# A change to a kernel

A Trainium2 kernel in raw Bass. Each change is traced through the code before it is run; then its result is given, and at the end why.

## The inputs

From the reference program:

~~~python
kernel_name = 'mk_flamingo_gated_d2_seqx_r8_74b1d4'
~~~

The reference program's inputs, by name, type and shape:

~~~text
x: float32 [4, 256, 256]
itok_BxS_13_99985: int32 [4, 256]
ctx_2048: float32 [4, 256, 256]
g_xattn: float32 [2]
g_ffn: float32 [2]
L0_ffn_w_gate: float32 [1024, 256]
L0_ffn_w_up: float32 [1024, 256]
L0_ffn_w_down: float32 [256, 1024]
L1_xattn_Wq: float32 [256, 2048]
L1_xattn_Wk: float32 [256, 2048]
L1_xattn_Wv: float32 [256, 2048]
L1_xattn_Wo: float32 [2048, 256]
L1_ffn_gate_w: float32 [32, 256]
L1_ffn_gate_bias: float32 [32]
L1_ffn_fc1_w: float32 [128, 256]
L1_ffn_fc2_w: float32 [256, 128]
L1_ffn_w1: float32 [32, 128, 128]
L1_ffn_w2: float32 [32, 128, 128]
L1_ffn_shared_up_w: float32 [512, 256]
L1_ffn_shared_down_w: float32 [256, 512]
~~~

## The kernel

This version passes the check below. Parts that the changes do not touch are left out, as marked.

~~~python
import concourse.bass as bass
from concourse import mybir
from contextlib import ExitStack
def flamingo_two_layer_kernel(nc, x, ids, ctx_t, g_xattn, g_ffn, w_gate_t, w_up_t, w_down_t,
                              w_blocks, w_tail, gate_w_t, gate_bias, fc1_t, fc2_t, ident_in, had_in, cw_scratch, k_scratch, v_scratch, out, batches):
    F32, F32R, BF16, I32 = mybir.dt.float32, mybir.dt.float32r, mybir.dt.bfloat16, mybir.dt.int32
    ALU, ACT, AX = mybir.AluOpType, mybir.ActivationFunctionType, mybir.AxisListType
    P = 128
    T, D = x.shape
    NB = batches
    S = T // NB
    NT = T // P
    DC = D // P
    NG = 2
    GN = NT // NG
    GT = T // NG
    GB = NB // NG
    INTER = w_gate_t.shape[1]
    IC = INTER // P
    NH = 4 * w_blocks.shape[1]
    NU = NG * NH
    E = gate_w_t.shape[1]
    NGRP, TOPG = 4, 2
    EG = E // NGRP
    SI = 4 * P
    SC = SI // P
    NI = NG * E
    LN_EPS, Q_EPS = 1e-5, 1e-5
    ROUTED_SCALE = 2.5
    TOK_PER_EXPERT = 12500 // NB
    ROUND = 12582912.0
    RSQRT_GUESS = float(0x5F3759DF - 2**31)
    QK_SCALE = float(P) ** -0.5
    W_COUNT = float(INTER * D)
    CW_LEAST = 1e-30
    ctx = ExitStack()
    with ctx:
        def sb(name, shape, dt=F32, where=None):
            return (where or ctx).enter_context(nc.sbuf_tensor(name, shape, dt))
        def sem(name):
            return ctx.enter_context(nc.semaphore(name))
# ... lines 42 to 54 left out
        ln_t = sb("ln_t", [P, NT])
        ln_i = sb("ln_i", [P, NT], I32)
        nmax = sb("nmax", [P, GB, 2])
        esum = sb("esum", [P, GB, 2])
        rsum = sb("rsum", [P, GB, 2])
        fc1_raw = sb("fc1_raw", [P, DC, P])
        fc1_hi = sb("fc1_hi", [P, DC, P], F32R)
        fc1_lo = sb("fc1_lo", [P, DC, P], F32R)
        fc2 = sb("fc2", [P, D])
        gw_raw = sb("gw_raw", [P, DC, E])
        gw_hi = sb("gw_hi", [P, DC, E], F32R)
        gw_lo = sb("gw_lo", [P, DC, E], F32R)
        gbias = sb("gbias", [P, E])
        before = sb("before", [P, NGRP, NGRP])
        cwT = [sb(f"cwT{g}", [P, P]) for g in range(NG)]
        early = ExitStack()
        cT_hi = sb("cT_hi", [P, DC, NB * S], F32R, early)
        cT_lo = sb("cT_lo", [P, DC, NB * S], F32R, early)
        kv_w_hi = [sb(f"kv_w_hi{i}", [P, 4 * D], F32R, early) for i in range(2)]
# ... lines 74 to 77 left out
        def head_weights(q, where):
            wq_hi[q] = sb(f"wq_hi{q}", [P, 4 * D], F32R, where)
            wq_lo[q] = sb(f"wq_lo{q}", [P, 4 * D], F32R, where)
            wo_hi[q] = sb(f"wo_hi{q}", [P, 4 * D], F32R, where)
            wo_lo[q] = sb(f"wo_lo{q}", [P, 4 * D], F32R, where)
        head_weights(1, early)
        region = ExitStack()
# ... lines 85 to 121 left out
        region = ExitStack()
# ... lines 123 to 137 left out
        region = ExitStack()
        def keep(*tensors):
            for t in tensors:
                n = 1
                for d in t.shape[1:]:
                    n *= d
                sb("under_" + t.name, [P, n], F32, region)
# ... lines 145 to 171 left out
        cwv = sb("cwv", [P, GN * E], F32, router)
        cwy = sb("cwy", [P, GN * E], F32, router)
        cwt = sb("cwt", [P, GN * E], F32, router)
        router.close()
        keep(wo_hi[0], wo_lo[0])
        e_r = [sb(f"e_r{i}", [P, GT], F32, region) for i in range(2)]
        e_hi = [sb(f"e_hi{i}", [P, GT], F32R, region) for i in range(3)]
        e_lo = [sb(f"e_lo{i}", [P, GT], F32R, region) for i in range(3)]
        e_sq = [sb(f"e_sq{i}", [P, GT], F32, region) for i in range(2)]
        yl = [sb(f"yl{g}", [P, GT], F32, region) for g in range(NG)]
        ex_hi, ex_lo = [None] * 2, [None] * 2
        ex_hi[0] = sb("ex_hi0", [P, 4 * D], F32R, region)
        ex_lo[0] = sb("ex_lo0", [P, 4 * D], F32R, region)
        for q in (2, 3):
            keep(wq_hi[q], wq_lo[q], wo_hi[q], wo_lo[q])
        xl_hi[1] = sb("xl_hi1", [P, GT], F32R, region)
        xl_lo[1] = sb("xl_lo1", [P, GT], F32R, region)
        ex_hi[1] = sb("ex_hi1", [P, 4 * D], F32R, region)
        ex_lo[1] = sb("ex_lo1", [P, 4 * D], F32R, region)
        e_hi.append(sb("e_hi3", [P, GT], F32R, region))
        e_lo.append(sb("e_lo3", [P, GT], F32R, region))
        region.close()
        ps = ctx.enter_context(nc.psum_tensor("ps", [P, 8, 512], F32))
        ld_const, ld_had, ld_ids, ld_gates = sem("ld_const"), sem("ld_had"), sem("ld_ids"), sem("ld_gates")
        ld_ctx = [sem(f"ld_ctx{g}") for g in range(NG)]
        ld_x = [sem(f"ld_x{g}") for g in range(NG)]
        ld_w = [sem(f"ld_w{i}") for i in range(3)]
        ld_small = sem("ld_small")
        ld_blk = [sem(f"ld_blk{i}") for i in range(2)]
        ld_k = [sem(f"ld_k{i}") for i in range(2)]
        ld_v = [sem(f"ld_v{i}") for i in range(2)]
# ... lines 203 to 238 left out
            sem("su_filled"), sem("su_relu"), sem("su_hi_done"), sem("su_taken"), sem("s_done"))
        sd_added = sem("sd_added")
        ln_counted, ln_ready = sem("ln_counted"), sem("ln_ready")
        sc_done, sbias_done, gtop_done, masked_done, left_done, wsel_done, wden_done = (
            sem("sc_done"), sem("sbias_done"), sem("gtop_done"), sem("masked_done"), sem("left_done"), sem("wsel_done"), sem("wden_done"))
        cw_ready, cwT_filled, cwT_done = sem("cw_ready"), sem("cwT_filled"), sem("cwT_done")
        up_filled, root_done, e_hi_done, e_sq_done, down_done = (
            sem("up_filled"), sem("root_done"), sem("e_hi_done"), sem("e_sq_done"), sem("down_done"))
        low_by_pool, low_by_dve = sem("low_by_pool"), sem("low_by_dve")
        yl_done, y4_filled, y4_taken = sem("yl_done"), sem("y4_filled"), sem("y4_taken")
        block = ctx.enter_context(nc.Block())
        Q_BANK, S_BANK, P_BANK, O_BANK, Y_BANK = [0, 1], [2, 3], [4, 5], 1, [6, 7]
        Y0_PAIR = [6, 0, 2, 6, 0, 2, 6, 0]
        UP_BANK = [2, 3, 4, 5]
        BLOCKS = [("K", 0), ("V", 0), ("K", 1), ("V", 1), ("K", 2), ("Q", 0), ("K", 3), ("O", 0), ("V", 2), ("Q", 1), ("V", 3),
                  ("O", 1), ("V", 0), ("Q", 2), ("K", 1), ("O", 2), ("V", 1), ("Q", 3), ("K", 2), ("V", 2), ("O", 3),
                  ("K", 3), ("V", 3), ("S", 0), ("D", 0)] + [("E", q) for q in range(E // 4)]
        STEP_OF_BLOCK = {0: 10, 1: 11, 2: 12, 3: 13, 4: 14, 5: 15, 7: 16, 8: 17, 9: 18, 11: 19, 12: 20, 13: 21, 15: 22,
                         22: 23, 24: 24, 27: 25, 30: 26, 31: 27}
        UNIT_OF_BLOCK = {0: 28, 4: 29, 6: 30, 9: 31, 10: 32}
        LOW_UNIT_OF_BLOCK = {1: 28, 4: 29, 6: 30, 9: 31, 10: 32}
        TASK_IN_STEP = {"m11": ("M", 0), "e11": ("M", 1), "e22": ("N", 0), "m23": ("N", 1), "e23": ("L", 0), "m24": ("X", 0),
                        "e24": ("U", 0), "m25": ("U", 1), "e25": ("U", 2), "m26": ("U", 3), "e30": ("C", 0)}
        TASK_IN_UNIT = {6: ("N", 0), 8: ("N", 1), 10: ("L", 0), 11: ("X", 0), 13: ("U", 0), 15: ("U", 1), 17: ("U", 2), 19: ("U", 3),
                        23: ("C", 0)}
        SHARED_DOWN = {3: (0, 0), 4: (0, 1), 5: (0, 2), 9: (0, 3), 61: (1, 0), 62: (1, 1), 63: (1, 2)}
        def result_at(n):
            return (0, slice(0, D)) if n == NT - 1 else (Y_BANK[n % GN // 2], slice(n % 2 * D, (n % 2 + 1) * D))
        def low_on_pool(i):
            return i in (1, 3, 6, 8, 10, 12, 27, 29, 31) if i < E else i % 3 == 1
        def lows(i, on_pool):
            return sum(low_on_pool(k) == on_pool for k in range(i + 1))
        UNITS, SLOT, SLOT_ENDS = [], {}, {}
# ... lines 272 to 278 left out
        NF = len(UNITS)
        FILLS = {"s0": 3, "s1": 1, "a11": 1, "y2": 1, "y6": 4, "u0": 2, "g1": 1, "u1": 3, "f0": 3, "g2": 1, "f1": 2, "d4": 0, "d5": 1, "c6": 1, "d6": 2}
        FRONT_UNITS = sum(FILLS.values())
# ... lines 282 to 284 left out
        FILL_AT = {}
        for key, n in FILLS.items():
            FILL_AT[key] = range(sum(map(len, FILL_AT.values())), sum(map(len, FILL_AT.values())) + n)
        def fills(key):
            return FILL_AT.get(key, ())
        def fill_bank(k):
            if k in FILL_AT["y2"] or k in FILL_AT["y6"]:
                return 4 + k % 2
            if k < FRONT_UNITS:
                return k % 2
            key = slots[k - FRONT_UNITS]
            return 5 if key == "e0" else 1 if key[0] == "m" else 0
        def units_of(u, what):
            g, quad = u // NH, u % NH // 4
            return [k for k, (kind, q, n, half, j) in enumerate(UNITS)
                    if kind == what and q == quad and half == g and (kind == "V" or n == u % 4)]
        def is_raw(u, what):
            return units_of(u, what)[0] < FRONT_UNITS
        def raws(u, what):
            return sum(is_raw(v, what) for v in range(u + 1))
        def stores_into(b, k):
            return sum(1 if i < FRONT_UNITS else 2 for i in range(b, k + 1, 4))
        STAGES = [("G", 0), ("U", 0), ("H", 2), ("C", 3), ("F", 1), ("D", 3)]
        FFN = [("Q", 0)]
# ... lines 309 to 346 left out
        def _(sp):
            def load_context(g):
                s = slice(g * GT, (g + 1) * GT)
                sp.dma_start(cT_raw[:, :, s], ctx_t[:, s].rearrange("(c p) n -> p c n", p=P)).then_inc(ld_ctx[g], 16)
            def load_block(j):
                kind, quad = BLOCKS[j]
                if j >= 2:
                    sp.wait_ge(blk_done, j - 1)
                src = w_blocks["KVQO".index(kind), quad] if kind in "KVQO" else w_tail["SDE".index(kind) + quad]
                sp.dma_start(blk_raw[j % 2][:, :], src).then_inc(ld_blk[j % 2], 16)
# ... lines 357 to 363 left out
            sp.dma_start(ids_col[:, :], ids.rearrange("(n p) -> p n", p=P),
                         allow_slow_non_contiguous=True).then_inc(ld_ids, 16)
            sp.dma_start(gl[:, 0:2], g_xattn.rearrange("(a t) -> a t", a=1).broadcast_to([P, 2])).then_inc(ld_gates, 16)
            sp.dma_start(gl[:, 2:4], g_ffn.rearrange("(a t) -> a t", a=1).broadcast_to([P, 2])).then_inc(ld_gates, 16)
# ... lines 368 to 373 left out
            sp.dma_start(gw_raw[:, :, :], gate_w_t.rearrange("(c p) n -> p c n", p=P)).then_inc(ld_small, 16)
            sp.dma_start(fc2[:, :], fc2_t).then_inc(ld_small, 16)
            sp.dma_start(gbias[:, :], gate_bias.rearrange("(a t) -> a t", a=1).broadcast_to([P, E])).then_inc(ld_small, 16)
            def store(key):
# ... lines 378 to 430 left out
            def store_weights(g):
                sp.wait_ge(cwT_done, g + 1)
                for j in range(GN):
                    sp.dma_start(scratch[:, g, j, :], cwT[g][j * E:(j + 1) * E, :]).then_inc(cw_stored, 16)
                sp.wait_ge(cw_stored, 16 * GN * (g + 1))
            def load_row(i):
                g, e = i // E, i % E
                if i >= 4:
                    sp.wait_ge(root_done, i - 3)
                sp.dma_start(cw_row[i % 4][:, :], cw_scratch[e:e + 1, g * GT:(g + 1) * GT].broadcast_to([P, GT])).then_inc(ld_cw[i % 4], 16)
# ... lines 441 to 452 left out
                        load_row(i)
            def store_out(g, n0, n1):
                t0, t1 = g * GN + n0, g * GN + n1
                sp.wait_ge(y4_taken, t1)
                sp.dma_start(out[t0 * P:t1 * P, :].rearrange("(n p) d -> p n d", p=P), xr[:, t0:t1, :]).then_inc(out_stored, 16)
            for i in range(4, NI):
                if i == E:
                    store_weights(1)
                load_row(i)
                if i - 4 in UNIT_OF_BLOCK and UNIT_OF_BLOCK[i - 4] + 1 < len(BLOCKS):
                    load_block(UNIT_OF_BLOCK[i - 4] + 1)
                if i == E + 14:
                    store_out(0, 0, GN)
            store_out(1, 0, 2)
            store_out(1, 2, 3)
            store_out(1, 3, GN)
            sp.wait_ge(out_stored, 16 * 4)
        @block.gpsimd
        def _(pool):
            steps = [0]
            def own(ins):
                steps[0] += 1
                ins.then_inc(pool_step, 1)
                pool.wait_ge(pool_step, steps[0])
            nc.gpsimd.memset(ones[:, :], 1.0).then_inc(set_up, 1)
            def block_low(j):
                pool.wait_ge(blk_hi_done, j + 1)
                hi, lo = block_parts(j)
                nc.gpsimd.tensor_tensor(lo[:, :], blk_raw[j % 2][:, :], hi[:, :].bitcast(F32), ALU.subtract).then_inc(blk_done, 1)
            def key_low(u):
                if u < NU and is_raw(u, "K"):
                    pool.wait_ge(k_hi_done, raws(u, "K"))
                    k = k_hl[u % 2]
                    nc.gpsimd.tensor_tensor(k[:, 1, :], k[:, 1, :].bitcast(F32), k[:, 0, :].bitcast(F32), ALU.subtract).then_inc(k_done, 1)
            def value_low(u):
                if u < NU and is_raw(u, "V"):
                    pool.wait_ge(v_hi_done, raws(u, "V"))
                    v = v_hl[u % 2]
                    nc.gpsimd.tensor_tensor(v[:, 1, :], v[:, 1, :].bitcast(F32), v[:, 0, :].bitcast(F32), ALU.subtract).then_inc(v_done, 1)
            pool.wait_ge(blk_hi_done, 1)
            for n in range(4):
# ... lines 494 to 500 left out
            for i in range(3):
# ... lines 502 to 505 left out
                own(nc.gpsimd.tensor_scalar(wraw[i][:, :], wraw[i][:, :], ROUND + 1.0, ROUND - 1.0, ALU.min, ALU.max))
                nc.gpsimd.tensor_scalar(wq8[i][:, :], wraw[i][:, :], -ROUND, 1.0, ALU.add, ALU.mult).then_inc(w_ternary, 1)
            nc.gpsimd.memset(before[:, :, :], 0.0).then_inc(set_up, 1)
            pool.wait_ge(set_up, 2)
            for a in range(1, NGRP):
                last = nc.gpsimd.memset(before[:, a, 0:a], 1.0)
            last.then_inc(set_up, 1)
            pool.wait_ge(ld_small, 64)
            nc.gpsimd.tensor_copy(gw_hi[:, :, :], gw_raw[:, :, :])
            own(nc.gpsimd.tensor_copy(fc1_hi[:, :, :], fc1_raw[:, :, :]))
            nc.gpsimd.tensor_tensor(gw_lo[:, :, :], gw_raw[:, :, :], gw_hi[:, :, :].bitcast(F32), ALU.subtract)
            nc.gpsimd.tensor_tensor(fc1_lo[:, :, :], fc1_raw[:, :, :], fc1_hi[:, :, :].bitcast(F32), ALU.subtract).then_inc(small_split, 1)
            pool.wait_ge(scales_ready, 1)
            block_low(2)
            block_low(3)
            for n in range(NT):
                pool.wait_ge(inner_done, n + 1)
                if n:
                    pool.wait_ge(fly_done, n)
                half = INTER // 2
                src = inner[:, n % 2, :]
                nc.gpsimd.tensor_tensor(fly[:, 0:half], src[:, 0:half], src[:, half:INTER], ALU.add)
                nc.gpsimd.tensor_tensor(fly[:, half:INTER], src[:, 0:half], src[:, half:INTER], ALU.subtract).then_inc(fly_step, 1)
                pool.wait_ge(fly_step, n + 1)
                f = fly[:, :].rearrange("p (a two c) -> p a two c", a=2, two=2)
                d = src.rearrange("p (a two c) -> p a two c", a=2, two=2)
                nc.gpsimd.tensor_tensor(d[:, :, 0], f[:, :, 0], f[:, :, 1], ALU.add)
                nc.gpsimd.tensor_tensor(d[:, :, 1], f[:, :, 0], f[:, :, 1], ALU.subtract).then_inc(fly_done, 1)
                if n == 0:
                    block_low(4)
# ... lines 536 to 547 left out
            def normalise(u, b):
                pool.wait_ge(rsum_done, GB * u + b + 1)
                nc.gpsimd.tensor_tensor(probs[:, b, :, :], probs[:, b, :, :],
                                        rsum[:, b, :].unsqueeze(2).to_broadcast([P, 2, S]), ALU.mult).then_inc(probs_done, 1)
            def shared_low(n):
                pool.wait_ge(su_taken, n + 1)
                nc.gpsimd.tensor_tensor(s_lo[:, n % SC, :], s_sq[:, n % 2, :], s_hi[:, n % SC, :].bitcast(F32), ALU.subtract)\
                    .then_inc(s_done, 1)
            G = nc.gpsimd
            def newton(v, y, t):
                own(G.tensor_tensor(t, y, y, ALU.mult))
                own(G.tensor_tensor(t, t, v, ALU.mult))
                own(G.tensor_scalar(t, t, 0.5, -1.5, ALU.mult, ALU.add))
                return G.tensor_tensor(y, t, y, ALU.mult)
            def norm_factors(g, n):
                c = slice(g * GN, (g + 1) * GN)
                v, y, t = ln_v[:, c], ln_y[:, c], ln_t[:, c]
                pool.wait_ge(ln_counted, n)
                own(G.tensor_scalar(v, mv[:, c, 1], LN_EPS, None, ALU.add))
                own(G.tensor_scalar(y.bitcast(I32), v.bitcast(I32), -0.5, RSQRT_GUESS, ALU.mult, ALU.add))
                own(newton(v, y, t))
                own(newton(v, y, t))
                newton(v, y, t).then_inc(ln_ready, 1)
            def biased(g):
                pool.wait_ge(sc_done, g + 1)
                G.tensor_tensor(sbias[:, :, :], sc[:, :, :], gbias[:, :].unsqueeze(1).to_broadcast([P, GN, E]), ALU.add)\
                    .then_inc(sbias_done, 1)
# ... lines 575 to 590 left out
                def per_group(m):
                    return m[:, :, :].rearrange("p n q -> p (n q)").unsqueeze(2).to_broadcast([P, GN * NGRP, EG])
                def by_group(m):
                    return m[:, :, :].rearrange("p n (q k) -> p (n q) k", k=EG)
# ... lines 595 to 597 left out
            def choose(g):
                pool.wait_ge(left_done, g + 1)
                own(G.tensor_tensor(sel[:, :, :], masked[:, :, :], left[:, :, :], ALU.subtract))
                own(G.tensor_scalar(sel[:, :, :], sel[:, :, :], 0.0, None, ALU.is_gt))
                G.tensor_tensor(wsel[:, :, :], sel[:, :, :], sc[:, :, :], ALU.mult).then_inc(wsel_done, 1)
            def roots_begin(g):
                pool.wait_ge(wden_done, g + 1)
                own(G.tensor_tensor(cw[:, :, :], wsel[:, :, :], wden[:, :].unsqueeze(2).to_broadcast([P, GN, E]), ALU.mult))
                own(G.tensor_scalar(cwv[:, :], cw_flat, CW_LEAST, None, ALU.max))
                own(G.tensor_scalar(cwy[:, :].bitcast(I32), cwv[:, :].bitcast(I32), -0.5, RSQRT_GUESS, ALU.mult, ALU.add))
            def roots_step():
                own(newton(cwv[:, :], cwy[:, :], cwt[:, :]))
            def roots_end():
                G.tensor_tensor(cw_flat, cw_flat, cwy[:, :], ALU.mult).then_inc(cw_ready, 1)
# ... lines 612 to 644 left out
            def expert_low(i):
                if i >= NI or not low_on_pool(i):
                    return
                pool.wait_ge(e_sq_done, i + 1)
                if i == 3:
                    pool.wait_ge(y2_filled, 2 * NG)
                if i >= 4:
                    pool.wait_ge(down_done, i - 3)
                nc.gpsimd.tensor_tensor(e_lo[i % 4][:, :], e_sq[i % 2][:, :], e_hi[i % 4][:, :].bitcast(F32), ALU.subtract)\
                    .then_inc(low_by_pool, 1)
# ... lines 655 to 679 left out
        def _(act):
            def norm_hi(k, g, bank):
                act.wait_ge(hT_filled, k * NG + g + 1)
                nc.scalar.activation(hT_hi[:, :, g * GT:(g + 1) * GT], ps[:, bank:bank + 2, :], ACT.Copy).then_inc(hT_hi_done, 1)
            def block_high(j):
                act.wait_ge(ld_blk[j % 2], 16 * (j // 2 + 1))
                if j in SLOT:
                    earlier = [m for m in SLOT if m < j and SLOT[m] == SLOT[j]]
                    if earlier:
                        act.wait_ge(kv_filled, SLOT_ENDS[earlier[-1]])
                elif BLOCKS[j][0] == "S":
                    act.wait_ge(kv_filled, NF)
                elif j >= UNIT_OF_BLOCK[0]:
                    act.wait_ge(y2_filled, 4)
                nc.scalar.activation(block_parts(j)[0][:, :], blk_raw[j % 2][:, :], ACT.Copy).then_inc(blk_hi_done, 1)
            def take(key):
                for k in fills(key):
                    act.wait_ge(kv_filled, k + 1)
                    if k >= 4:
                        act.wait_ge(kv_stored[k % 4], 16 * stores_into(k % 4, k - 1))
                    if k < FRONT_UNITS:
                        nc.scalar.activation(kv_out[k % 4][:, :].bitcast(F32), ps[:, fill_bank(k), :], ACT.Copy).then_inc(kv_taken, 1)
                    else:
                        nc.scalar.activation(kv_hi[k % 4][:, :], ps[:, fill_bank(k), :], ACT.Copy).then_inc(kv_hi_done, 1)
# ... lines 704 to 714 left out
            def sum_weight(i):
                act.wait_ge(ld_w[i], 16)
                return nc.scalar.activation(wq8[i][:, :], wraw[i][:, :], ACT.Abs, accum_out=wsum[:, i:i + 1])
            def first_expert(g):
                act.wait_ge(a_filled, NB * g + 1)
                nc.scalar.activation(a_sel[:, g, :, :], ps[:, 2:4, :], ACT.Copy).then_inc(a_first_copied, 1)
# ... lines 721 to 730 left out
            for g in range(NG):
# ... lines 732 to 737 left out
                act.wait_ge(z_ready, g + 1)
                nc.scalar.activation(z_hi[:, g, :, :], a_sel[:, g, :, :], ACT.Copy).then_inc(z_hi_done, 1)
            take("y2")
            take("y6")
            block_high(2)
            def tokens_back(g):
                act.wait_ge(q1T_filled, g + 1)
                b = pair_of["Q", g]
                nc.scalar.activation(qT[:, g, :, :], ps[:, b:b + 2, :], ACT.Copy, bias=-ROUND).then_inc(q1T_done, 1)
            def key_high(u):
                if u < NU and is_raw(u, "K"):
                    act.wait_ge(ld_k[u % 2], 16 * (u // 2 + 1))
                    nc.scalar.activation(k_hl[u % 2][:, 0, :], k_hl[u % 2][:, 1, :].bitcast(F32), ACT.Copy).then_inc(k_hi_done, 1)
            def value_high(u):
                if u < NU and is_raw(u, "V"):
                    act.wait_ge(ld_v[u % 2], 16 * (u // 2 + 1))
                    nc.scalar.activation(v_hl[u % 2][:, 0, :], v_hl[u % 2][:, 1, :].bitcast(F32), ACT.Copy).then_inc(v_hi_done, 1)
            def query_high(u):
                act.wait_ge(q_filled, u + 1)
                nc.scalar.activation(qT_hi[u % 2][:, :], ps[:, Q_BANK[u == 1], :], ACT.Copy, scale=QK_SCALE).then_inc(q_hi_done, 1)
            tokens_back(0)
            for i in range(NT + 3):
# ... lines 760 to 770 left out
                if 0 <= i - 3 < NT:
                    act.wait_ge(q2T_filled, i - 2)
                    b = pair_of["C", i - 3]
                    nc.scalar.activation(q2T[:, :, :], ps[:, b:b + 2, :], ACT.Copy, bias=-ROUND).then_inc(q2T_done, 1)
                if 0 <= i - 1 < NT:
                    act.wait_ge(fT_filled, i)
                    b = pair_of["F", i - 1]
                    nc.scalar.activation(fT_hi[:, :, :], ps[:, b:b + 2, :], ACT.Copy).then_inc(fT_hi_done, 1)
                if i == 1:
                    take("f0")
# ... lines 781 to 807 left out
            def exponent(u, b):
                act.wait_ge(max_done, GB * u + b + 1)
                for t in range(2):
                    last = nc.scalar.activation(probs[:, b, t, :], ps[:, S_BANK[b], t * S:(t + 1) * S], ACT.Exp,
                                                bias=nmax[:, b, t:t + 1], accum_out=esum[:, b, t:t + 1])
                last.then_inc(exp_done, 1)
            def probs_high(u, b):
                act.wait_ge(p_filled, GB * u + b + 1)
                nc.scalar.activation(pT_hi[:, b, :, :].rearrange("p k q -> p (k q)"), ps[:, P_BANK[b], :], ACT.Copy).then_inc(p_hi_done, 1)
            def output_high(u):
                act.wait_ge(o_filled, u + 1)
                nc.scalar.activation(oT_hi[u % 2][:, :], ps[:, O_BANK, :], ACT.Copy).then_inc(o_hi_done, 1)
            def norm_chunk_high(g, c, bank, n):
                act.wait_ge(hT_filled, n)
                nc.scalar.activation(hT_hi[:, c, g * GT:(g + 1) * GT], ps[:, bank, :], ACT.Copy).then_inc(hT_hi_done, 1)
            def logits_exp(g, bank):
                act.wait_ge(logit_filled, g + 1)
                nc.scalar.activation(sc[:, :, :].rearrange("p n e -> p (n e)"), ps[:, bank, 0:GN * E], ACT.Exp, scale=-1.0)\
                    .then_inc(logit_exp, 1)
            def latent_high(g, bank):
                act.wait_ge(xl_filled, g + 1)
                if g == 0:
                    for b in range(4):
                        act.wait_ge(kv_stored[b], 16 * stores_into(b, NF - 1))
                nc.scalar.activation(xl_hi[g][:, :], ps[:, bank, :], ACT.Copy).then_inc(xl_hi_done, 1)
            def shared_high(n):
                act.wait_ge(su_relu, n + 1)
                if n >= SC:
                    act.wait_ge(sd_added, GN)
                nc.scalar.activation(s_hi[:, n % SC, :], s_sq[:, n % 2, :], ACT.Square).then_inc(su_hi_done, 1)
                nc.scalar.activation(s_sq[:, n % 2, :], s_sq[:, n % 2, :], ACT.Square).then_inc(su_taken, 1)
            def weights_back(g, bank):
                act.wait_ge(cwT_filled, g + 1)
                nc.scalar.activation(cwT[g][:, :], ps[:, bank, 0:P], ACT.Copy).then_inc(cwT_done, 1)
            def take_task(g, task, bank):
                kind, n = task
                if kind == "M":
                    norm_chunk_high(1, n, bank, 2 * NG + n)
                elif kind == "N":
                    norm_chunk_high(g, n, bank, 2 * NG + 2 + 2 * g + n)
                elif kind == "L":
                    logits_exp(g, bank)
                elif kind == "X":
                    latent_high(g, bank)
                elif kind == "C":
                    weights_back(g, bank)
# ... lines 854 to 878 left out
            def expert_square(i):
# ... lines 880 to 888 left out
                if i >= 2 and low_on_pool(i - 2):
                    act.wait_ge(low_by_pool, lows(i - 2, True))
                nc.scalar.activation(e_sq[i % 2][:, :], e_r[i % 2][:, :], ACT.Square).then_inc(e_sq_done, 1)
            for i in range(3):
                expert_square(i)
            for i in range(NI):
                expert_square(i + 3)
                if i in TASK_IN_UNIT:
                    take_task(1, TASK_IN_UNIT[i], 1)
                if i in (15, 17, 19, 21):
                    shared_high(SC + (i - 15) // 2)
                if i == E + 1:
                    act.wait_ge(down_done, E)
                    nc.scalar.activation(yl[0][:, :], ps[:, 0, :], ACT.Copy).then_inc(yl_done, 2)
                if i in UNIT_OF_BLOCK:
                    block_high(UNIT_OF_BLOCK[i])
            act.wait_ge(down_done, NI)
            for half in range(2):
                s = slice(half * 2 * P, (half + 1) * 2 * P)
                nc.scalar.activation(yl[1][:, s], ps[:, 1, s], ACT.Copy).then_inc(yl_done, 1)
        @block.vector
        def _(dve):
            steps = [0]
            V = nc.vector
            def own(ins):
                steps[0] += 1
                ins.then_inc(dve_step, 1)
                dve.wait_ge(dve_step, steps[0])
            def stats(n):
                return V.bn_stats(st[:, n, :], xr[:, n, :])
            def factors_begin(t0, t1):
                for n in range(t0, t1):
                    last = V.bn_aggr(mv[:, n, :], st[:, n, :])
                own(last)
                v, y = ln_v[:, t0:t1], ln_y[:, t0:t1]
                own(V.tensor_scalar(v, mv[:, t0:t1, 1], LN_EPS, None, ALU.add))
                own(V.tensor_scalar(ln_i[:, t0:t1], v.bitcast(I32), 1, None, ALU.logical_shift_right))
                own(V.tensor_scalar(y.bitcast(I32), ln_i[:, t0:t1], -1.0, RSQRT_GUESS, ALU.mult, ALU.add))
            def newton(t0, t1, count):
                v, y, t = ln_v[:, t0:t1], ln_y[:, t0:t1], ln_t[:, t0:t1]
                for _ in range(count):
                    own(V.scalar_tensor_tensor(t, y, 0.5, y, ALU.mult, ALU.mult))
                    own(V.tensor_tensor(t, t, v, ALU.mult))
                    own(V.scalar_tensor_tensor(y, t, 1.5, y, ALU.subtract, ALU.mult))
            def factors(t0, t1):
                factors_begin(t0, t1)
                newton(t0, t1, 3)
            def scaled(g):
                for n in range(g * GN, (g + 1) * GN):
                    last = V.tensor_scalar(h[:, n, :], xr[:, n, :], mv[:, n, 0:1], ln_y[:, n:n + 1], ALU.subtract, ALU.mult)
                return last
            def norm(g, counted=0):
                for n in range(g * GN + counted, (g + 1) * GN):
                    last = stats(n)
                own(last)
                factors(g * GN, (g + 1) * GN)
                return scaled(g)
            def norm_lo(k, g, bank):
                dve.wait_ge(hT_hi_done, k * NG + g + 1)
                s = slice(g * GT, (g + 1) * GT)
                V.tensor_tensor(hT_lo[:, :, s], ps[:, bank:bank + 2, :], hT_hi[:, :, s].bitcast(F32), ALU.subtract).then_inc(hT_done, 1)
            def context_low(g):
                s = slice(g * GT, (g + 1) * GT)
                dve.wait_ge(ctx_hi_done, g + 1)
                V.tensor_tensor(cT_lo[:, :, s], cT_raw[:, :, s], cT_hi[:, :, s].bitcast(F32), ALU.subtract).then_inc(ctx_done, 1)
            context_low(0)
            dve.wait_ge(ld_x[0], 16)
# ... lines 956 to 959 left out
            for c, (hi_done, done) in enumerate(((first_hi_done, first_T_done), (hT_hi_done, hT_done))):
                dve.wait_ge(hi_done, 1)
                V.tensor_tensor(hT_lo[:, c, 0:GT], ps[:, 6 + c, :], hT_hi[:, c, 0:GT].bitcast(F32), ALU.subtract).then_inc(done, 1)
                if c == 0:
                    stats(GN + 2)
# ... lines 965 to 974 left out
            def gates_and_means():
                dve.wait_ge(tanh_done, 1)
                own(V.tensor_scalar(tgm[:, :, :], tgm[:, :, :], tg[:, 0:1], None, ALU.mult))
                dve.wait_ge(wtot_filled, 1)
                own(V.tensor_scalar(wmean[:, :], ps[:, 7, 0:3], 1.0 / W_COUNT, Q_EPS, ALU.mult, ALU.max))
                V.tensor_scalar(fdown[:, :], wmean[:, 2:3], tg[:, 2:3], 1.0 / 128.0, ALU.mult, ALU.mult)
                V.reciprocal(wscale[:, :], wmean[:, :]).then_inc(wscale_done, 1)
            for g in range(NG):
# ... lines 983 to 999 left out
                dve.wait_ge(z_hi_done, g + 1)
                V.tensor_tensor(z_lo[:, g, :, :], a_sel[:, g, :, :], z_hi[:, g, :, :].bitcast(F32), ALU.subtract).then_inc(z_done, 1)
            def add_experts(tiles, counted=None):
                before = {}
# ... lines 1004 to 1036 left out
            def query_low(u):
                dve.wait_ge(q_hi_done, u + 1)
                V.scalar_tensor_tensor(qT_lo[u % 2][:, :], ps[:, Q_BANK[u == 1], :], QK_SCALE, qT_hi[u % 2][:, :].bitcast(F32),
                                       ALU.mult, ALU.subtract).then_inc(q_done, 1)
            def probs_low(u, b):
                dve.wait_ge(p_hi_done, GB * u + b + 1)
                V.tensor_tensor(pT_lo[:, b, :, :].rearrange("p k q -> p (k q)"), ps[:, P_BANK[b], :],
                                pT_hi[:, b, :, :].rearrange("p k q -> p (k q)").bitcast(F32), ALU.subtract).then_inc(p_done, 1)
            def output_low(u):
                dve.wait_ge(o_hi_done, u + 1)
                V.tensor_tensor(oT_lo[u % 2][:, :], ps[:, O_BANK, :], oT_hi[u % 2][:, :].bitcast(F32), ALU.subtract).then_inc(o_done, 1)
            def take_max(u, b):
                dve.wait_ge(s_filled, GB * u + b + 1)
                V.tensor_reduce(nmax[:, b, :], ps[:, S_BANK[b], :].rearrange("p (t k) -> p t k", t=2), AX.X, ALU.max,
                                negate=True).then_inc(max_done, 1)
            def invert_sum(u, b):
                dve.wait_ge(exp_done, GB * u + b + 1)
                V.reciprocal(rsum[:, b, :], esum[:, b, :]).then_inc(rsum_done, 1)
            def add_attention(n):
                dve.wait_ge(y2_filled, n // 2 + 1)
                V.scalar_tensor_tensor(xr[:, n, :], ps[:, Y_BANK[n % GN // 2], (n % 2) * D:(n % 2 + 1) * D], tg[:, 1:2],
                                       xr[:, n, :], ALU.mult, ALU.add).then_inc(y2_taken, 1)
            def count(n):
                dve.wait_ge(y2_taken, n + 1)
                return stats(n)
            def aggregate(g):
                for n in range(g * GN, (g + 1) * GN):
                    last = V.bn_aggr(mv[:, n, :], st[:, n, :])
                last.then_inc(ln_counted, 1)
            def normalise(k, tiles):
                dve.wait_ge(ln_ready, k + tiles[0] // GN)
                for n in tiles:
                    last = V.tensor_scalar(h[:, n, :], xr[:, n, :], mv[:, n, 0:1], ln_y[:, n:n + 1], ALU.subtract, ALU.mult)
                return last
            def fill_low(key):
                for k in fills(key):
                    dve.wait_ge(kv_hi_done, k + 1 - FRONT_UNITS)
                    V.tensor_tensor(kv_out[k % 4][:, :], ps[:, fill_bank(k), :], kv_hi[k % 4][:, :].bitcast(F32),
                                    ALU.subtract).then_inc(kv_split, 1)
            def norm_chunk_low(g, c, bank, n):
                dve.wait_ge(hT_hi_done, n)
                s = slice(g * GT, (g + 1) * GT)
                V.tensor_tensor(hT_lo[:, c, s], ps[:, bank, :], hT_hi[:, c, s].bitcast(F32), ALU.subtract).then_inc(hT_done, 1)
            def latent_low(g, bank):
                dve.wait_ge(xl_hi_done, g + 1)
                V.tensor_tensor(xl_lo[g][:, :], ps[:, bank, :], xl_hi[g][:, :].bitcast(F32), ALU.subtract).then_inc(xl_done, 1)
            def shared_relu(n, bank):
                dve.wait_ge(su_filled, n + 1)
                if n >= 2:
                    dve.wait_ge(s_done, n - 1)
                elif n == 0:
                    for b in range(4):
                        dve.wait_ge(kv_stored[b], 16 * stores_into(b, NF - 1))
                V.tensor_scalar(s_sq[:, n % 2, :], ps[:, bank, :], 0.0, None, ALU.max).then_inc(su_relu, 1)
            def scores_of_experts(g):
                dve.wait_ge(logit_exp, g + 1)
                flat = sc[:, :, :].rearrange("p n e -> p (n e)")
                own(V.tensor_scalar(flat, flat, 1.0, None, ALU.add))
                V.reciprocal(flat, flat).then_inc(sc_done, 1)
            def best_of_groups(g, tiles):
                dve.wait_ge(sbias_done, g + 1)
                for n in tiles:
                    for q in range(NGRP):
                        last = V.max(gtop[:, n * NGRP + q, :], sbias[:, n, q * EG:(q + 1) * EG])
                return last
            def best_experts(g):
                dve.wait_ge(masked_done, g + 1)
                for n in range(GN):
                    last = V.max(top8[:, n, :], masked[:, n, :])
                own(last)
                for n in range(GN):
                    last = V.match_replace(left[:, n, :], top8[:, n, :], masked[:, n, :], -3.4e38)
                last.then_inc(left_done, 1)
            def weight_sum(g):
                dve.wait_ge(wsel_done, g + 1)
                own(V.tensor_reduce(wden[:, :], wsel[:, :, :], AX.X, ALU.add))
                own(V.reciprocal(wden[:, :], wden[:, :]))
                V.scalar_tensor_tensor(wden[:, :], wden[:, :], ROUTED_SCALE - 1.0, wden[:, :], ALU.mult, ALU.add).then_inc(wden_done, 1)
# ... lines 1115 to 1137 left out
            for i in range(NT + 3):
# ... lines 1139 to 1160 left out
                if 0 <= i - 1 < NT:
# ... lines 1162 to 1164 left out
                    V.tensor_tensor(fT_lo[:, :, :].rearrange("p c t -> p (c t)"), ps[:, b:b + 2, :].rearrange("p a n -> p (a n)"),
                                    fT_hi[:, :, :].rearrange("p c t -> p (c t)").bitcast(F32), ALU.subtract).then_inc(fT_done, 1)
                if 0 <= i - 3 < NT:
                    n = i - 3
# ... lines 1169 to 1242 left out
            def root(i):
                if i >= NI:
                    return
                dve.wait_ge(up_filled, i + 1)
                dve.wait_ge(ld_cw[i % 4], 16 * (i // 4 + 1))
                if i >= 2:
                    dve.wait_ge(e_sq_done, i - 1)
                V.scalar_tensor_tensor(e_r[i % 2][:, :], ps[:, UP_BANK[i % 4], :], 0.0, cw_row[i % 4][:, :],
                                       ALU.max, ALU.mult).then_inc(root_done, 1)
            def expert_low(i):
                if i >= NI or low_on_pool(i):
                    return
                dve.wait_ge(e_sq_done, i + 1)
                if i >= 4:
                    dve.wait_ge(down_done, i - 3)
                V.tensor_tensor(e_lo[i % 4][:, :], ps[:, UP_BANK[i % 4], :], e_hi[i % 4][:, :].bitcast(F32), ALU.subtract)\
                    .then_inc(low_by_dve, 1)
            def add_result(n):
                dve.wait_ge(y4_filled, n // 2 + 1 if n < NT - 1 else NT // 2 + 1)
                bank, s = result_at(n)
                V.scalar_tensor_tensor(xr[:, n, :], ps[:, bank, s], tg[:, 3:4],
                                       xr[:, n, :], ALU.mult, ALU.add).then_inc(y4_taken, 1)
            for i in range(3):
                root(i)
                if i >= 1:
                    expert_low(i - 1)
            for i in range(NI):
# ... lines 1270 to 1292 left out
                    normalise(2, range(GN + 2, NT)).then_inc(h_ready, 1)
                elif i == 11:
                    scores_of_experts(1)
                elif i == 12:
                    best_of_groups(1, range(GN)).then_inc(gtop_done, 1)
                elif i == 15:
                    best_experts(1)
                elif i == 17:
                    weight_sum(1)
                elif i == E + 5:
                    add_result(0)
                    add_result(1)
                elif i == E + 6:
                    add_result(2)
                    add_result(3)
            for n in range(GN, NT):
                add_result(n)
        @block.tensor
        def _(pe):
            mm = nc.tensor.matmul
            def product(dst, lhs, rhs, first=True, last=True, check=True):
                (l_hi, l_lo), (r_hi, r_lo) = lhs, rhs
                kw = {} if check else {"skip_group_check": True}
                mm(dst, l_lo, r_hi, start=first, stop=False, **kw)
                mm(dst, l_hi, r_lo, start=False, stop=False, **kw)
                return mm(dst, l_hi, r_hi, start=False, stop=last, **kw)
            def both(hi, lo, *at):
                return hi[at], lo[at]
            A = slice(None)
            def transpose_norm(k, g, bank):
                pe.wait_ge(h_ready, k * NG + g + 1)
                for c in range(DC):
                    for j in range(GN):
                        last = nc.tensor.transpose(ps[:, bank + c, j * P:(j + 1) * P], h[:, g * GN + j, c * P:(c + 1) * P], ident)
                    if k == 0 and g == 0 and c == 0:
                        last.then_inc(first_T_filled, 1)
                last.then_inc(hT_filled, 1)
# ... lines 1330 to 1367 left out
            def query(u):
                g, quad, n = u // NH, u % NH // 4, u % 4
                pe.wait_ge(hT_done, 2 * NG + 1 if g else NG + 1)
                pe.wait_ge(blk_done, BLOCKS.index(("Q", quad)) + 1)
                if u < 2:
                    pe.wait_ge(kv_taken, FRONT_UNITS)
# ... lines 1374 to 1399 left out
            def probs_back(u, b):
                pe.wait_ge(probs_done, GB * u + b + 1)
                if u:
                    pe.wait_ge(p_done, GB * (u - 1) + b + 1)
                else:
                    wait_freed(last_user[4])
                    pe.wait_ge(kv_split, FILL_AT["e0"][-1] + 1 - FRONT_UNITS)
                for k in range(2):
                    for t in range(2):
                        last = nc.tensor.transpose(ps[:, P_BANK[b], k * S + t * P:k * S + (t + 1) * P],
                                                   probs[:, b, t, k * P:(k + 1) * P], ident)
                last.then_inc(p_filled, 1)
            def output(u, b):
# ... lines 1413 to 1427 left out
                if b == GB - 1:
                    last.then_inc(o_filled, 1)
            def add_head(u, half):
                head, quad = u % NH, u % NH // 4
                if head == 0:
                    if u == 0:
                        wait_freed(last_user[6])
                    else:
                        pe.wait_ge(y2_taken, 2 * (half + 1))
                pe.wait_ge(blk_done, BLOCKS.index(("O", quad)) + 1)
                pe.wait_ge(o_done, u + 1)
                at = slice(u % 4 * D, (u % 4 + 1) * D)
# ... lines 1440 to 1449 left out
            def wait_freed(user):
                done = user[1] + 1
                if user[0] == "N":
                    done += NG
                pe.wait_ge(freed[user[0]], done)
# ... lines 1455 to 1519 left out
            for g in range(NG):
                if g:
                    pe.wait_ge(hT_done, 2)
                for e in range(NB):
# ... lines 1524 to 1542 left out
                    if g == 0 and e == 3:
                        pe.wait_ge(set_up, 1)
                        pe.wait_ge(wsum_done, 1)
                        pe.wait_ge(hT_done, 2)
                        mm(ps[:, 7, 0:3], ones[:, :], wsum[:, :], start=True, stop=True).then_inc(wtot_filled, 1)
                    if g == 1 and e == 1:
                        fill_units("a11")
# ... lines 1550 to 1617 left out
            def step_task(key):
                if key in TASK_IN_STEP:
                    u = int(key[1:])
                    if key[0] == "e":
                        pe.wait_ge(q_done, min(u + 3, NU))
                    else:
                        pe.wait_ge(o_done, u - 1)
                    do_task(0, TASK_IN_STEP[key], 1 if key[0] == "m" else 0)
            def expert_weights(i, second):
                e = i % E
                j = BLOCKS.index(("E", e // 4))
                at = second * 4 * P + e % 4 * P
                return j, both(*block_parts(j), A, slice(at, at + P))
            def up(i):
# ... lines 1632 to 1638 left out
                if i >= 4:
                    pe.wait_ge(root_done, i - 3)
                    if not low_on_pool(i - 4):
                        pe.wait_ge(low_by_dve, lows(i - 4, False))
                elif i < 2:
                    pe.wait_ge(exp_done, GB * (NU - 1) + i + 1)
                else:
                    pe.wait_ge(p_done, GB * (NU - 1) + i - 1)
                product(ps[:, UP_BANK[i % 4], :], w, both(xl_hi[g], xl_lo[g], A, A)).then_inc(up_filled, 1)
            def down(i):
                g = i // E
                if i == 0:
                    pe.wait_ge(q_done, NU)
                elif i == E:
                    pe.wait_ge(cwT_done, NG)
                j, w = expert_weights(i, 1)
                pe.wait_ge(low_by_pool if low_on_pool(i) else low_by_dve, lows(i, low_on_pool(i)))
                product(ps[:, g, :], w, both(e_hi[i % 4], e_lo[i % 4], A, A), i % E == 0, i % E == E - 1, check=False).then_inc(down_done, 1)
            def shared_down(g, n):
                j = BLOCKS.index(("D", 0))
                if n == 0:
                    pe.wait_ge(s_done, SC * (g + 1))
                    pe.wait_ge(blk_done, j + 1)
                    if g:
                        pe.wait_ge(y4_taken, GN)
                    else:
                        pe.wait_ge(y2_taken, NT)
                bank, at = result_at(g * GN + n)
                for c in range(SC):
                    last = product(ps[:, bank, at], both(s_hi, s_lo, A, c, slice(n * P, (n + 1) * P)),
                                   both(*block_parts(j), A, slice(c * D, (c + 1) * D)), c == 0 and at.start == 0, False, check=False)
                last.then_inc(sd_added, 1)
            def routed_out(g, n):
                pe.wait_ge(yl_done, 2 * g + n // 2 + 1)
                bank, at = result_at(g * GN + n)
                ends = n % 2 == 1 or g * GN + n == NT - 2
                last = mm(ps[:, bank, at], yl[g][:, n * P:(n + 1) * P], fc2[:, :], start=False, stop=ends, skip_group_check=True)
                if ends:
                    last.then_inc(y4_filled, 1)
            for u in range(NU + 2):
                for b in range(GB):
                    if u < NU:
                        scores(u, b)
                    if 1 <= u <= NU:
                        probs_back(u - 1, b)
                    if b == 0:
# ... lines 1685 to 1717 left out
def kernel(**inputs):
# ... lines 1719 to 1722 left out
    B, S, D = a["x"].shape
    T, P = B * S, 128
    heads = a["L1_xattn_Wq"].shape[1] // P
    def by_head(w):
        return w.reshape(D // P, P, heads // 4, 4, P).transpose(2, 1, 3, 0, 4).reshape(heads // 4, P, 4 * D)
    def by_rows(w):
        return w.reshape(-1, P, w.shape[1]).transpose(1, 0, 2).reshape(P, -1)
    def by_four(w):
        return w.reshape(-1, 4, *w.shape[1:]).transpose(0, 3, 1, 2).reshape(len(w) // 4, P, -1)
# ... lines 1732 to 1758 left out
    args = [nc.dram_tensor(k, v.shape, mybir.dt.from_np(v.dtype), kind="ExternalInput").ap() for k, v in arrays.items()]
    experts = a["L1_ffn_gate_w"].shape[0]
    scratch = nc.dram_tensor("cw_scratch", (experts, T), mybir.dt.float32, kind="Internal").ap()
    k_scratch = nc.dram_tensor("k_scratch", (2, heads, P, 2, T // 2), mybir.dt.float32, kind="Internal").ap()
    v_scratch = nc.dram_tensor("v_scratch", (2, heads, P, 2, T // 2 // P, P), mybir.dt.float32, kind="Internal").ap()
    out = nc.dram_tensor("out", (T, D), mybir.dt.float32, kind="ExternalOutput").ap()
# ... lines 1765 to 1768 left out
~~~

## The check

Each version is built for the chip and then run in the instruction-level simulator with its race detector on. The run must end, and the outputs must be finite and agree with the reference within bounds. A version can fail by a data race, a semaphore race, a deadlock, NaN or inf, wrong values, a read of memory that it has not written, or a refusal by the build. The simulator fills memory that was never written with NaN and refuses most reads of bytes that still belong to an earlier tile.

## Change 1, to the kernel above

~~~diff
--- before.py
+++ after.py
@@ -61,6 +61,8 @@
         fc1_hi = sb("fc1_hi", [P, DC, P], F32R)
         fc1_lo = sb("fc1_lo", [P, DC, P], F32R)
         fc2 = sb("fc2", [P, D])
+        fc2_hi = sb("fc2_hi", [P, D], F32R)
+        fc2_lo = sb("fc2_lo", [P, D], F32R)
         gw_raw = sb("gw_raw", [P, DC, E])
         gw_hi = sb("gw_hi", [P, DC, E], F32R)
         gw_lo = sb("gw_lo", [P, DC, E], F32R)
@@ -178,7 +180,8 @@
         e_hi = [sb(f"e_hi{i}", [P, GT], F32R, region) for i in range(3)]
         e_lo = [sb(f"e_lo{i}", [P, GT], F32R, region) for i in range(3)]
         e_sq = [sb(f"e_sq{i}", [P, GT], F32, region) for i in range(2)]
-        yl = [sb(f"yl{g}", [P, GT], F32, region) for g in range(NG)]
+        yl_hi = [sb(f"yl_hi{g}", [P, GT], F32R, region) for g in range(NG)]
+        yl_lo = [sb(f"yl_lo{g}", [P, GT], F32R, region) for g in range(NG)]
         ex_hi, ex_lo = [None] * 2, [None] * 2
         ex_hi[0] = sb("ex_hi0", [P, 4 * D], F32R, region)
         ex_lo[0] = sb("ex_lo0", [P, 4 * D], F32R, region)
@@ -245,7 +248,7 @@
         up_filled, root_done, e_hi_done, e_sq_done, down_done = (
             sem("up_filled"), sem("root_done"), sem("e_hi_done"), sem("e_sq_done"), sem("down_done"))
         low_by_pool, low_by_dve = sem("low_by_pool"), sem("low_by_dve")
-        yl_done, y4_filled, y4_taken = sem("yl_done"), sem("y4_filled"), sem("y4_taken")
+        yl_hi_done, yl_done, y4_filled, y4_taken = sem("yl_hi_done"), sem("yl_done"), sem("y4_filled"), sem("y4_taken")
         block = ctx.enter_context(nc.Block())
         Q_BANK, S_BANK, P_BANK, O_BANK, Y_BANK = [0, 1], [2, 3], [4, 5], 1, [6, 7]
         Y0_PAIR = [6, 0, 2, 6, 0, 2, 6, 0]
@@ -255,8 +258,9 @@
                   ("K", 3), ("V", 3), ("S", 0), ("D", 0)] + [("E", q) for q in range(E // 4)]
         STEP_OF_BLOCK = {0: 10, 1: 11, 2: 12, 3: 13, 4: 14, 5: 15, 7: 16, 8: 17, 9: 18, 11: 19, 12: 20, 13: 21, 15: 22,
                          22: 23, 24: 24, 27: 25, 30: 26, 31: 27}
-        UNIT_OF_BLOCK = {0: 28, 4: 29, 6: 30, 9: 31, 10: 32}
-        LOW_UNIT_OF_BLOCK = {1: 28, 4: 29, 6: 30, 9: 31, 10: 32}
+        UNIT_OF_BLOCK = {0: 28, 6: 29, 7: 30, 10: 31, 16: 32}
+        LOW_UNIT_OF_BLOCK = {1: 28, 6: 29, 7: 30, 10: 31, 16: 32}
+        LOAD_AT_ROW = {4: 29, 8: 30, 13: 31, 16: 32}
         TASK_IN_STEP = {"m11": ("M", 0), "e11": ("M", 1), "e22": ("N", 0), "m23": ("N", 1), "e23": ("L", 0), "m24": ("X", 0),
                         "e24": ("U", 0), "m25": ("U", 1), "e25": ("U", 2), "m26": ("U", 3), "e30": ("C", 0)}
         TASK_IN_UNIT = {6: ("N", 0), 8: ("N", 1), 10: ("L", 0), 11: ("X", 0), 13: ("U", 0), 15: ("U", 1), 17: ("U", 2), 19: ("U", 3),
@@ -459,8 +463,8 @@
                 if i == E:
                     store_weights(1)
                 load_row(i)
-                if i - 4 in UNIT_OF_BLOCK and UNIT_OF_BLOCK[i - 4] + 1 < len(BLOCKS):
-                    load_block(UNIT_OF_BLOCK[i - 4] + 1)
+                if i in LOAD_AT_ROW:
+                    load_block(LOAD_AT_ROW[i])
                 if i == E + 14:
                     store_out(0, 0, GN)
             store_out(1, 0, 2)
@@ -512,8 +516,10 @@
             last.then_inc(set_up, 1)
             pool.wait_ge(ld_small, 64)
             nc.gpsimd.tensor_copy(gw_hi[:, :, :], gw_raw[:, :, :])
+            nc.gpsimd.tensor_copy(fc2_hi[:, :], fc2[:, :])
             own(nc.gpsimd.tensor_copy(fc1_hi[:, :, :], fc1_raw[:, :, :]))
             nc.gpsimd.tensor_tensor(gw_lo[:, :, :], gw_raw[:, :, :], gw_hi[:, :, :].bitcast(F32), ALU.subtract)
+            nc.gpsimd.tensor_tensor(fc2_lo[:, :], fc2[:, :], fc2_hi[:, :].bitcast(F32), ALU.subtract)
             nc.gpsimd.tensor_tensor(fc1_lo[:, :, :], fc1_raw[:, :, :], fc1_hi[:, :, :].bitcast(F32), ALU.subtract).then_inc(small_split, 1)
             pool.wait_ge(scales_ready, 1)
             block_low(2)
@@ -899,13 +905,13 @@
                     shared_high(SC + (i - 15) // 2)
                 if i == E + 1:
                     act.wait_ge(down_done, E)
-                    nc.scalar.activation(yl[0][:, :], ps[:, 0, :], ACT.Copy).then_inc(yl_done, 2)
+                    nc.scalar.activation(yl_hi[0][:, :], ps[:, 0, :], ACT.Copy).then_inc(yl_hi_done, 2)
                 if i in UNIT_OF_BLOCK:
                     block_high(UNIT_OF_BLOCK[i])
             act.wait_ge(down_done, NI)
             for half in range(2):
                 s = slice(half * 2 * P, (half + 1) * 2 * P)
-                nc.scalar.activation(yl[1][:, s], ps[:, 1, s], ACT.Copy).then_inc(yl_done, 1)
+                nc.scalar.activation(yl_hi[1][:, s], ps[:, 1, s], ACT.Copy).then_inc(yl_hi_done, 1)
         @block.vector
         def _(dve):
             steps = [0]
@@ -1257,6 +1263,10 @@
                     dve.wait_ge(down_done, i - 3)
                 V.tensor_tensor(e_lo[i % 4][:, :], ps[:, UP_BANK[i % 4], :], e_hi[i % 4][:, :].bitcast(F32), ALU.subtract)\
                     .then_inc(low_by_dve, 1)
+            def routed_low(g, half):
+                dve.wait_ge(yl_hi_done, 2 * g + half + 1)
+                s = slice(half * 2 * P, (half + 1) * 2 * P)
+                V.tensor_tensor(yl_lo[g][:, s], ps[:, g, s], yl_hi[g][:, s].bitcast(F32), ALU.subtract).then_inc(yl_done, 1)
             def add_result(n):
                 dve.wait_ge(y4_filled, n // 2 + 1 if n < NT - 1 else NT // 2 + 1)
                 bank, s = result_at(n)
@@ -1299,12 +1309,17 @@
                     best_experts(1)
                 elif i == 17:
                     weight_sum(1)
+                elif i == E + 2:
+                    routed_low(0, 0)
+                    routed_low(0, 1)
                 elif i == E + 5:
                     add_result(0)
                     add_result(1)
                 elif i == E + 6:
                     add_result(2)
                     add_result(3)
+            routed_low(1, 0)
+            routed_low(1, 1)
             for n in range(GN, NT):
                 add_result(n)
         @block.tensor
@@ -1672,7 +1687,8 @@
                 pe.wait_ge(yl_done, 2 * g + n // 2 + 1)
                 bank, at = result_at(g * GN + n)
                 ends = n % 2 == 1 or g * GN + n == NT - 2
-                last = mm(ps[:, bank, at], yl[g][:, n * P:(n + 1) * P], fc2[:, :], start=False, stop=ends, skip_group_check=True)
+                last = product(ps[:, bank, at], both(yl_hi[g], yl_lo[g], A, slice(n * P, (n + 1) * P)), both(fc2_hi, fc2_lo, A, A),
+                               False, ends, check=False)
                 if ends:
                     last.then_inc(y4_filled, 1)
             for u in range(NU + 2):
~~~

### Trace

1. The diff, in order.
- Persistent `fc2_hi`, `fc2_lo` are added, `[P, D]` F32R.
- In `region`, two `yl` buffers become four: `yl_hi`, `yl_lo`, each `[P, GT]`.
- Semaphore `yl_hi_done` is added.
- `UNIT_OF_BLOCK` and `LOW_UNIT_OF_BLOCK` move blocks 29 to 32 later; `LOAD_AT_ROW` is new, and SP loads by it.
- Pool makes `fc2_hi` and `fc2_lo`.
- ACT writes `yl_hi[0]` from bank 0 and `yl_hi[1]` in two halves from bank 1, raising `yl_hi_done`.
- DVE gains `routed_low`, reading bank `g`, writing `yl_lo`, raising `yl_done`; it is called at `E + 2` and after the loop.
- PE's `routed_out` uses `product` in place of one fp32 matmul.

2. Sizes. `BLOCKS` has 25 entries before the E blocks, and the last unit entry is 32, so E // 4 = 8, E = 32 and NI = 64. `SHARED_DOWN` keys 61 to 63 agree. With `GT` at 512 (a bank holds 512 fp32 and `ps[:, bank, :]` fills it), each `yl` piece is 2048 bytes. An expert block is 8P wide and `4 * D` wide, so D = 256 and `fc2_hi` is 1024 bytes.

3. Space and placement. Persistent growth is 2048 bytes and region growth is 4096 bytes. The total cannot be formed, because the allocation lines are left out. Do the `under_` placeholders still lie over the weights? Between `keep(wo_hi[0], wo_lo[0])` and `keep(wq_hi[2], ...)` the region held 12 * 2048 + 2 * 4096 = 32768 bytes; it now holds 36864. If the placeholders matched the real weights before, they are one 4 KiB buffer late now, and `ex_lo[0]` would lie over `wq_hi[2]`. Both the real addresses and `block_parts` are unprinted, so this stays a risk and is not a finding.

4. `fc2` split. Pool waits `ld_small` 64, which the `fc2` load also raises. `fc2_hi` is copied before `own(fc1_hi)`, and `fc2_lo` is formed after that wait. Could a Pool core read another core's stale part? Writer and reader use the same partitions, and the Trainium skill says core k serves partitions 16k to 16k+15 in each instruction, starting the next after its own share. `gw_hi` has the same position. `small_split` rises on the last subtract; its PE wait is unprinted.

5. Block loads. SP calls `load_row(i)`, then loads 29 at row 4, 30 at 8, 31 at 13, 32 at 16.
- Row 4: block 29 needs `blk_done` 28, so blocks up to 27 are split.
- Row 8: block 30 needs 29; block 28 is raised on ACT at unit 0 and lowered at Pool unit 1.
- Row 13: block 31 needs 30, so block 29 low, Pool unit 6 after ACT unit 6. ACT unit 6 has just done `expert_square(9)`, needing rows to 9, which are issued.
- Row 16: block 32 needs block 30 low at unit 7, after `expert_square(10)`. Rows to 16 are issued.
- The consumers: `block_high(31)` at ACT unit 10 follows square 13, with row 13 issued before load 31. `block_high(32)` at unit 16 needs load 32, issued before row 17.

No cycle forms. Block 29 holds experts 16 to 19, high at unit 6; block 32 holds 28 to 31, high at unit 16. Both precede first use by several units.

6. Raw buffers. Blocks 29 and 31 share `blk_raw[1]`; load 31 waits for block 29's low, whose own wait covers the high. Loads 30 and 32 on `blk_raw[0]` are guarded the same way. `ld_blk` counts 16 per load, one in flight per parity.

7. Group 0 of the routed result. ACT waits `down_done` E, copies bank 0 whole and adds 2 to `yl_hi_done`. DVE at trip 34 waits 1, then 2, reads halves of bank 0 and raises `yl_done` to 1, 2. ACT's single copy is complete before either wait passes, so no overlap arises on bank 0. Is there a deadlock? ACT trip 33 needs `expert_square(36)`; the root calls in the loop are unprinted, but the three-unit lead seen in the prologue puts root 36 before DVE trip 34. PE's call position is left out.

8. Bank 0 afterwards. `result_at(NT - 1)` is bank 0. `shared_down(1, 0)` waits `y4_taken` GN, and DVE's `add_result(0..3)` come after `routed_low(0, ...)`, whose outputs feed the matmuls those results wait for. The low reads of bank 0 are ordered before its reuse.

9. Group 1 on bank 1. ACT waits `down_done` 64, then issues two copies:
- half 0 reads `ps[:, 1, 0:256]` and makes `yl_hi_done` 3;
- half 1 reads `ps[:, 1, 256:512]` and makes it 4.

DVE runs `routed_low(1, 0)` with `dve.wait_ge(yl_hi_done, 3)`, then reads `ps[:, 1, 0:256]`. Does anything hold that read until ACT's second copy finishes? The wait is 2 * 1 + 0 + 1 = 3, satisfied by the first half alone. ACT has no wait between halves and starts the second at once. DVE's earlier work, the last roots and lows, is finished, as `down_done` 64 depended on it. So ACT reads columns 256 to 511 of bank 1 while DVE reads columns 0 to 255 of bank 1, on all 128 partitions.

10. Are disjoint columns and two reads harmless? The Trainium skill's PSUM page says no: two different engines on one bank and quadrant collide, reads against reads and disjoint columns included. Before the change only ACT read bank 1 here. The printed code otherwise keeps to banks: `result_at` places the last tile in bank 0, so DVE can take tile 6 from bank 7 while PE fills the last.

11. Second half and PE. `routed_low(1, 1)` waits 4 and is clear of ACT. PE waits `yl_done` 3 for tiles 0 and 1, 4 for tiles 2 and 3; `yl_hi` is covered through DVE's wait. PE writes banks 6, 7 and 0, not 1.

12. `product(..., False, ends, check=False)` passes start False on its first matmul, so accumulation onto the shared product continues; the low-low term is omitted as elsewhere. Operands are F32R on both sides, as in `down`. The values would be right if the memory layout holds.

13. Weighing. The layout shift of step 3 could corrupt weights or race, and space could be refused, but neither can be shown from the printed lines. Step 9 is traceable in full: one bank, two engines, nothing ordering them, near the end of the run. The forecast is a PSUM bank conflict between ACT's second half copy and DVE's first `routed_low` of group 1.

Verdict before the run: it fails with a data race (chance of passing: 13 in 100).

### Result

The version read memory that it had not written, or went out of bounds.

~~~text
RuntimeError: Attempt to read data for sbuf tensor wq_hi2 (id: 104) accessed memory that's potentially conflicting with
  - ex_lo0 (line 39, 
~~~

## Trying a fix

Step 3 left this as a risk. The cut message shows a read of `wq_hi2` meeting `ex_lo0`. Twelve 2048-byte buffers became fourteen before the second `keep`, so `ex_lo0` moved 4096 bytes. Those bytes belong after that `keep`. Step 9's bank overlap also needs a wait for both halves.

~~~diff
--- before.py
+++ after.py
@@ -182,5 +182,4 @@
         e_sq = [sb(f"e_sq{i}", [P, GT], F32, region) for i in range(2)]
         yl_hi = [sb(f"yl_hi{g}", [P, GT], F32R, region) for g in range(NG)]
-        yl_lo = [sb(f"yl_lo{g}", [P, GT], F32R, region) for g in range(NG)]
         ex_hi, ex_lo = [None] * 2, [None] * 2
         ex_hi[0] = sb("ex_hi0", [P, 4 * D], F32R, region)
@@ -194,4 +193,5 @@
         e_hi.append(sb("e_hi3", [P, GT], F32R, region))
         e_lo.append(sb("e_lo3", [P, GT], F32R, region))
+        yl_lo = [sb(f"yl_lo{g}", [P, GT], F32R, region) for g in range(NG)]
         region.close()
         ps = ctx.enter_context(nc.psum_tensor("ps", [P, 8, 512], F32))
@@ -1265,5 +1265,5 @@
                     .then_inc(low_by_dve, 1)
             def routed_low(g, half):
-                dve.wait_ge(yl_hi_done, 2 * g + half + 1)
+                dve.wait_ge(yl_hi_done, 2 * g + 2)
                 s = slice(half * 2 * P, (half + 1) * 2 * P)
                 V.tensor_tensor(yl_lo[g][:, s], ps[:, g, s], yl_hi[g][:, s].bitcast(F32), ALU.subtract).then_inc(yl_done, 1)
~~~

The buffers before the second `keep` again total 32768 bytes, so `ex_lo0` and the placeholders return to their places relative to the weights. The region total equals that of the failing version, which built. Waits for 2 and 4 keep DVE off a bank ACT is reading. The remaining risks are an earlier tenant under the tail, where `yl_lo` now lies, and the unprinted position of PE's `routed_out`, which could close a cycle; both look modest. Chance of passing: 77 in 100.

The patched version passed the check.

The pass confirms that moving `yl_lo` clears the refusal and that the tail has room. It cures the placement fault. The change of wait was not run alone, so nothing shows that the check needed it; the patched version was not run on a chip. DVE's first group 1 half can no longer overlap ACT's second copy. A single whole-bank ACT copy adding 2, as in group 0, was another place to mend.

## Why change 1 failed

`keep(...)` allocates `under_` placeholders so that later buffers skip bytes still in use. They protect only by position: each covers its tensor while the bytes allocated before it in the region stay the same and the region keeps its place relative to the tensor. Before the change those bytes kept `ex_lo0` clear of `wq_hi2`. This rule comes from the code's placeholder layout. The lines that allocate `wq_hi2` are left out, so its address cannot be computed here; the overlap is read from the message and from the pass once those bytes were restored.

On a chip (not run) the two tensors would share addresses too, so a write to `ex_lo0` before the last read of `wq_hi2` would replace weights and give wrong values.

The trace in hindsight. Step 3 reached the cause and let it go: it called the shift "a risk and is not a finding" because addresses were unprinted. It left unchecked what `keep` is for. "under_" + t.name with the tensor's own size, in call order, makes sense if each placeholder lies on its tensor, and the diff resizes none of the kept weights. A shift of one whole `ex_lo0` was strong evidence of an overlap. Step 13 therefore set aside the fault that stopped the run, and the verdict named a data race instead.

Steps 9 and 10 are sound about the chip's bank rule, but no run tested that overlap: the failing version stopped on the placement fault, and the patched version makes DVE wait for 4, after both of ACT's copies.

To carry over. When a buffer is added to a region laid out by order with placeholders over live tensors, add up the bytes before each later placeholder: any net change there moves the placeholder off the tensor it protects, unless that tensor moves by as much, and growth can push an ordinary buffer onto that tensor.
